# A change to a kernel

A Trainium2 kernel in raw Bass. Each change is traced through the code before it is run; then its result is given, and at the end why.

## The inputs

From the reference program:

~~~python
kernel_name = 'mk_prb_d1_jaxref_r8_a6d265'
~~~

The reference program's inputs, by name, type and shape:

~~~text
L0_attn_x: float32 [16, 256, 128]
L0_attn_Wq: float32 [128, 128]
L0_attn_bq: float32 [128]
L0_attn_Wl: float32 [128, 32]
L0_attn_bl: float32 [32]
L0_attn_Wk: float32 [32, 128]
L0_attn_bk: float32 [128]
L0_attn_Wv: float32 [32, 128]
L0_attn_bv: float32 [128]
L0_attn_Wo: float32 [128, 128]
L0_attn_bo: float32 [128]
L0_ffn_Wq: float32 [128, 256]
L0_ffn_bq: float32 [256]
L0_ffn_bn_gamma: float32 [32]
L0_ffn_bn_beta: float32 [32]
L0_ffn_sub_key0: float32 [32, 16]
L0_ffn_sub_key1: float32 [32, 16]
L0_ffn_expert_down: float32 [128, 128]
L0_ffn_expert_up: float32 [128, 128]
~~~

## The kernel

This version passes the check below. Parts that the changes do not touch are left out, as marked.

~~~python
from contextlib import ExitStack
import numpy as np
import concourse.bass as bass
from concourse import mybir
F32 = mybir.dt.float32
BF16 = mybir.dt.bfloat16
ALU = mybir.AluOpType
ACT = mybir.ActivationFunctionType
AX = mybir.AxisListType.X
P = 128
NEG = -1.0e20
C_ID, C_AVG, C_GRP = 0, 128, 256
# ... lines 13 to 22 left out
def program(nc, x, Wq, bq, Wl, bl, Wk, bk, Wv, bv, Wo, bo,
            fWq, fbq, gamma, beta, key0, key1, down, up, const, scratch, out):
    B, S, D = x.shape
    T = B * S
    NT = T // P
    CH = 512
    NC = T // CH
    TC = CH // P
    BT = S // P
    L = Wl.shape[1]
    H, DH = 16, 8
    NPAIR = H // 2
    SCALE = float(DH) ** -0.5
    VC = DH + 1
    VT = 2 * H * VC
    FH, FQ = 8, 32
    G = 2 * FH
    NK = 32
    TOP = 4
    KP = NK + TOP
    E = down.shape[0]
    TERMS = 6
    ROWS = TERMS * DH
# ... lines 46 to 48 left out
    RING = 4
    LAG = 11
# ... lines 51 to 54 left out
    with ctx:
# ... lines 56 to 60 left out
        ident = cst[:, C_ID:C_ID + P]
        ident_b = ident.bitcast(BF16).rearrange("p (n a) -> p n a", a=2)[:, :, 1]
# ... lines 63 to 66 left out
        wo_sb = sb("wo_sb", [P, D])
# ... lines 68 to 70 left out
        vecs = sb("vecs", [P, 10])
# ... lines 72 to 75 left out
        kblk = sb("kblk", [P, 8, NK])
        x_sb = sb("x_sb", [P, NT, D])
        xnT = sb("xnT", [P, T])
        gT = xnT
        st6 = sb("st6", [P, NT, 6]); mv = sb("mv", [P, NT, 2])
        ve = sb("ve", [P, NT]); sd = sb("sd", [P, NT]); rs = sb('rs', [P, NT])
        nm = ve
        eps = sb("eps", [P, 1])
        vhat = sb("vhat", [P, VC + NT * VT])
# ... lines 85 to 87 left out
        fqT = sb("fqT", [P, 2, T])
        rn_t = sb("rn_t", [P, CH]); rn = sb("rn", [P, NT, G])
        QS = sb("QS", [P, RING, NPAIR, S], BF16)
        KS = sb("KS", [P, RING, NPAIR, S], BF16)
        negm = sb("negm", [P, 2, BT, 2, NPAIR])
        mpart = sb("mpart", [P, BT, 2, 2, NPAIR], BF16)
        mT = sb("mT", [2 * H, S], BF16)
        Eb = sb("Eb", [P, 4, 2 * BT * S])
        xn_sb = Eb[:, 0, :].rearrange("p (a t d) -> p a t d", a=2, t=TC)
        sq = [Eb[:, 1 - i, :].rearrange("p (r n) -> p r n", r=2) for i in range(2)]
        q32 = Eb[:, 2, :].rearrange("p (r n) -> p r n", r=2)
        r32 = Eb[:, 3, :].rearrange("p (r n) -> p r n", r=2)
        Osb = sb("Osb", [P, 2, S])
        rden = sb("rden", [P, BT * H]); on = sb("on", [P, BT, D]); onT = sb("onT", [P, S])
        ysb = sb("ysb", [P, 2, BT, D])
        NH = BT * FH
        s_sb = sb("s_sb", [P, NH, 2, KP]); r_sb = sb("r_sb", [P, NH, KP])
        top8 = sb("top8", [P, NH, 2, 8]); top4 = sb("top4", [P, NH, 8])
        ZW = NK + 3 * TOP
        z_sb = sb("z_sb", [P, NH, ZW])
        den = sb("den", [P, NH, 2]); dinv = sb("dinv", [P, NH, 2])
        cmp = sb("cmp", [P, NH, TOP, TOP]); cm2 = sb("cm2", [P, NH, TOP, 2])
        ties = sb("ties", [P, NH, 6]); rank = sb("rank", [P, 4, NH, TOP])
        p0 = sb("p0", [P, NH, TOP]); p0s = sb("p0s", [P, NH, 2]); p0r = sb("p0r", [P, 3, NH])
# ... lines 112 to 117 stand in the diff
        psO, psM = bank[0][:, :], bank[1][:, :]
        psX = [psO, SI[1][:, 512:1024]]
        psQ, psK, psV = SJ[:, 0:512], SJ[:, 512:1024], SI[1][:, 0:512]
        psW = psQ
# ... lines 122 to 130 stand in the diff
            "ba bb bc bd bn dve_step "
            "ff sq n2 n2c n2r n2s rnT rn g g_ev "
            "si mx mh ms mt mt_ev mrow "
            "sj ex pv o_ev ct rd on onp onT "
            "fs fs_ev t8 t4 mr z ze es fd fe "
            "cmp c2 tie rk sel p0 ps p1 p2 dd fa rest "
            "pr last_pr wt wg y fin st0 st1 xb").split()
        s = {n: sem("s_" + n) for n in names}
        s_x = [sem(f"s_x{c}") for c in range(NC)]
        s_load = [sem(f"s_load{i}") for i in range(RING)]
        VSPLIT = 5
# ... lines 142 to 148 stand in the diff
            return col(v).unsqueeze(0).to_broadcast([4, FQ, 1])
        W0LOADS = [(cst[:, :], const), (wl_sb[:, :], Wl), (wkv_in[:, 0, :], Wk), (wkv_in[:, 1, :], Wv),
                   (vecs[0:L, 6:7], col(bl))]
        WLOADS = [(fwq_sb[:, :], fWq), (wq_sb[:, :], Wq), (vecs[:, 0:1], col(bq)), (vecs[:, 1:2], col(bk)),
                  (vecs[:, 7:8], col(bv)), (vecs[:, 4:5], col(fbq[0:P])), (vecs[:, 5:6], col(fbq[P:2 * P]))]
        W2LOADS = [(vecs[:, 2:3], four(gamma)), (vecs[:, 3:4], four(beta)),
                   (wo_sb[:, :], Wo), (down_sb[:, :], down), (up_sb[:, :], up),
                   (keys[:, 0, :], key0), (keys[:, 1, :], key1),
                   (bo_sb[:, :], bo.rearrange("(a n) -> a n", a=1).to_broadcast([P, D]))]
        NW0, NW, NW2 = (16 * len(w) for w in (W0LOADS, WLOADS, W2LOADS))
        NSPILL = 2 * PARTS
        NLOAD = 2 * sum(len(runs) for runs in RUNS)
        @block.sync
        def _(sp):
            for c in range(NC):
                sp.dma_start(x_sb[:, TC * c:TC * (c + 1), :], xt[:, TC * c:TC * (c + 1), :]).then_inc(s_x[c], 16)
                if c == 0:
                    for dst, src in W0LOADS:
                        sp.dma_start(dst, src).then_inc(s["w0"], 16)
                if c == 1:
                    for dst, src in WLOADS:
                        sp.dma_start(dst, src).then_inc(s["w"], 16)
            for dst, src in W2LOADS:
                sp.dma_start(dst, src).then_inc(s["w2"], 16)
            for e in range(2):
                r0 = 64 * e + ROWS
                ones = KS[r0:r0 + 2, :, :, :].rearrange("p a r n -> p (a r n)").bitcast(F32)
                sp.dma_start(ones.rearrange("p (a n) -> p a n", n=32),
                             const[0:2, C_ONE:C_END].unsqueeze(1).to_broadcast([2, RING * NPAIR * S // 64, 32])).then_inc(s["kone"], 16)
# ... lines 178 to 186 left out
            def load(b, e):
# ... lines 188 to 191 left out
                for t, dst in ((0, QS[:, b % RING]), (1, KS[:, b % RING])):
                    for term, part, length in RUNS[t]:
                        r0 = 64 * e + DH * term
                        src = scratch[t, c, NPAIR * e:NPAIR * (e + 1), part:part + length].rearrange("r a d n -> (a d) r n")
# ... lines 196 to 219 left out
        def _(act):
            A = nc.scalar.activation
            def first_part(c, t):
                nm = "qk"[t]
# ... lines 224 to 227 left out
            def second_part(c, t):
                nm = "qk"[t]
# ... lines 230 to 279 left out
            for slot in range(NSLOT):
                k = slot % 8
                if FILTER <= slot < FILTER + NC:
# ... lines 283 to 288 left out
                    A(sq[c % 2], fqT[:, :, c * CH:(c + 1) * CH], ACT.Square,
                      bias=bnv[:, 8:9], scale=bnv[:, 7:8]).then_inc(s["sq"], 1)
# ... lines 291 to 313 left out
                if k == 7 and 0 <= ba < B:
                    act.wait_ge(s["onp"], ba + 1)
                    if ba >= 1:
                        act.wait_ge(s["y"], ba)
                    A(onT[:, :], psM[:, 0:S], ACT.Identity, bias=vecs[:, 9:10]).then_inc(s["onT"], 1)
                by = (slot - LAG - 13) // 8
                if k == 0 and 0 <= by < B:
                    act.wait_ge(s["y"], by + 1)
                    if by >= 2:
                        act.wait_ge(s[f"st{by % 2}"], 16 * (by // 2))
                    A(ysb[:, by % 2, :, :].rearrange("p t d -> p (t d)"), psM[:, 0:S], ACT.Copy).then_inc(s["fin"], 1)
                n = slot - LAG
                if 0 <= n < NPAIR * B:
                    act.wait_ge(s["sj"], n + 1)
                    if n >= 4:
                        act.wait_ge(s["pv"], (n - 4) // 2 + 1)
                    elif n == 0:
# ... lines 331 to 333 left out
                    A(Eb[:, n % 4, :], SJ[:, :], ACT.Exp).then_inc(s["ex"], 1)
                if k == 0 and 0 <= b < B:
                    act.wait_ge(s["mt"], b + 1)
                    if b >= 1:
                        act.wait_ge(s["mrow"], 32 * b)
                    A(mT[:, :], psM[0:2 * H, 0:S], ACT.Copy).then_inc(s["mt_ev"], 1)
                if k == 6 and slot < NPAIR * B:
                    fb = fqT[:, :, slot // 8 * S:(slot // 8 + 1) * S]
                    A(fb, fb, ACT.Identity, bias=bnv[:, 8:9], scale=bnv[:, 7:8]).then_inc(s["ff"], 1)
                if slot == FILTER + NC:
                    act.wait_ge(s["n2r"], NC // 2)
                    A(rn_t[:, :], rn_t[:, :], ACT.Sqrt).then_inc(s["n2s"], 1)
# ... lines 346 to 351 stand in the diff
            turn = nc.tensor.transpose
            def project_qk(c):
                xc = xnT[:, c * CH:(c + 1) * CH]
                pe.wait_ge(s["xnT"], c + 1)
                if c >= 1:
                    pe.wait_ge(s["q_ev"], c)
                mm(psQ, wq_sb[:, :], xc, start=True, stop=True).then_inc(s["q"], 1)
                if c >= 1:
                    pe.wait_ge(s["k_ev"], c)
                mm(psK, wkv[:, 0, :], xc, start=True, stop=True).then_inc(s["k"], 1)
            def project_f(c):
                for r in range(2):
# ... lines 364 to 366 left out
                    mm(psF[i % 3], fwq_sb[:, r * P:(r + 1) * P], xnT[:, c * CH:(c + 1) * CH],
                       start=True, stop=True).then_inc(s["f"], 1)
            def project_v(c):
                xc = xnT[:, c * CH:(c + 1) * CH]
                if c >= 1:
                    pe.wait_ge(s["v_ev"], c)
                for t in range(TC):
                    last = mm(psV[:, t * P:(t + 1) * P], xc[:, t * P:(t + 1) * P], wkv[:, 1, :], start=True, stop=True)
                last.then_inc(s["v"], 1)
            def turn_x(c):
                pe.wait_ge(s["xn"], c + 1)
                if c >= 2:
                    pe.wait_ge(s["xnT"], c - 1)
                for t in range(TC):
                    last = turn(psX[c % 2][:, t * P:(t + 1) * P], xn_sb[:, c % 2, t, :], ident)
                last.then_inc(s["xT"], 1)
            pe.wait_ge(s["w0"], NW0)
# ... lines 384 to 407 left out
            pe.wait_ge(s["xnT"], NC)
# ... lines 409 to 412 left out
            pe.wait_ge(s["w2"], NW2)
            mm(psX[1][:, 0:E], down_sb[:, :], ident, start=True, stop=True).then_inc(s["dT"], 1)
            def si(n):
                b, pr = n // NPAIR, n % NPAIR
                if pr == 0:
                    pe.wait_ge(s_load[b % RING], 16 * NLOAD * (b // RING + 1))
                if n == 0:
                    pe.wait_ge(s["f_ev"], 2 * NC)
                elif n == 1:
                    pe.wait_ge(s["v_ev"], NC)
                    pe.wait_ge(s["downT"], 1)
                else:
                    pe.wait_ge(s["mx"], n - 1)
                for t in range(BT):
                    for e in range(2):
                        r = slice(64 * e, 64 * e + ROWS)
                        last = mm(SI[n % 2][:, (e * BT + t) * S:(e * BT + t + 1) * S],
                                  QS[r, b % RING, pr, t * P:(t + 1) * P], KS[r, b % RING, pr, :], start=True, stop=True)
                last.then_inc(s["si"], 1)
            def norms(c):
                pe.wait_ge(s["sq"], c + 1)
                if c >= 2 and c % 2 == 0:
                    pe.wait_ge(s["n2c"], c // 2)
                for r in range(2):
                    at = C_GRP + 120 - G * (c % 2) - 8 * r
                    for j in range(TC):
                        last = mm(psN[32 * j:32 * j + 32, (c // 2) * P:(c // 2 + 1) * P], cst[:, at:at + 32],
# ... lines 440 to 445 stand in the diff
                if slot == 0:
                    bn_variance()
                if slot == FILTER + NC + 1:
                    pe.wait_ge(s["n2s"], 1)
                    for t in range(NC // 2):
# ... lines 451 to 492 stand in the diff
                    norms(slot - FILTER)
                c = slot
                if c < NC:
                    if c >= 2:
                        pe.wait_ge(s["g_ev"], c - 1)
                    else:
                        pe.wait_ge(s["q_ev"], NC)
                        pe.wait_ge(s["k_ev"], NC)
                        pe.wait_ge(s["downT"], 1)
                    mm(psG[c % 2], downT[:, :], xnT[:, c * CH:(c + 1) * CH], start=True, stop=True).then_inc(s["g"], 1)
                if slot == 3:
                    pe.wait_ge(s["krep"], 1)
                    mm(psM[:, 0:NK], keys_rep[:, :, :, :].rearrange("k h a d -> k (h a d)"), cst[0:NK, 0:NK],
# ... lines 506 to 572 stand in the diff
            step = [0]
            V.memset(eps[:, :], LN_EPS).then_inc(s["eps"], 1)
            V.memset(vhat[:, VC + VSPLIT * TC * VT:], 0.0).then_inc(s["vzero2"], 1)
            dve.wait_ge(s["vzero2"], 1)
            V.memset(v_tiles(VSPLIT, NC)[:, :, DH:VC], 1.0).then_inc(s["vone"], 1)
            def chain(i):
                step[0] += 1
                i.then_inc(s["dve_step"], 1)
                dve.wait_ge(s["dve_step"], step[0])
            def q_ev(c):
                dve.wait_ge(s["q"], c + 1)
                if c == 0:
                    dve.wait_ge(s["w"], NW)
# ... lines 586 to 588 left out
                V.tensor_scalar(q32[:, 0, :], psQ, vecs[:, 0:1], SCALE, ALU.add, ALU.mult).then_inc(s["q_ev"], 1)
            def k_ev(c):
# ... lines 591 to 594 left out
                V.tensor_scalar(q32[:, 1, :], psK, vecs[:, 8:9], None, ALU.add).then_inc(s["k_ev"], 1)
            def v_rows(c):
                dve.wait_ge(s["v"], c + 1)
                if c == 0:
                    dve.wait_ge(s["vone"], 2)
                V.tensor_copy(v_tiles(c, c + 1)[:, :, 0:DH], psV.rearrange("p (n v) -> p n v", v=DH)).then_inc(s["v_ev"], 1)
# ... lines 601 to 618 left out
                V.tensor_copy(xnT[:, c * CH:(c + 1) * CH], psX[c % 2]).then_inc(s["xnT"], 1)
# ... lines 620 to 679 left out
            for slot in range(NSLOT):
                k = slot % 8
                b = slot // 8 - 1
                if slot < NPAIR * B:
                    bb, pr = slot // NPAIR, slot % NPAIR
# ... lines 685 to 687 left out
                    V.tensor_reduce(negm[:, bb % 2, :, :, pr].rearrange("p t e -> p e t"),
                                    SI[slot % 2][:, :].rearrange("p (e t j) -> p e t j", e=2, j=S),
                                    axis=AX, op=ALU.max, negate=True).then_inc(s["mx"], 1)
# ... lines 691 to 696 left out
                    V.tensor_tensor(wgT[:, :], psM[:, 0:S], gT[:, b * S:(b + 1) * S], ALU.mult).then_inc(s["wg"], 1)
                b = (slot - LAG - 10) // 8
                if k == 5 and 0 <= b < B:
                    dve.wait_ge(s["ct"], b + 1)
                    ct = psM.rearrange("p (c r) -> p c r", r=32)[:, :, 0:2 * VC].rearrange("p c (u v) -> p c u v", u=2)
# ... lines 702 to 715 left out
                if slot == FILTER + NC + 1:
# ... lines 717 to 720 left out
                    last.then_inc(s["rn"], 1)
                if k in (2, 3) and 0 <= b < B:
                    t = k - 2
                    dve.wait_ge(s["fs_ev"], 2 * b + t + 1)
                    if b >= 1:
                        dve.wait_ge(s["sel"], b)
                        dve.wait_ge(s["t4"], 2 * b)
                    for h in range(FH * t, FH * (t + 1)):
                        for a in range(2):
                            last = V.max(top8[:, h, a, :], s_sb[:, h, a, 0:NK])
                    last.then_inc(s["t8"], 1)
                if k == 6 and 0 <= b < B:
                    dve.wait_ge(s["ze"], b + 1)
                    if b >= 1:
                        dve.wait_ge(s["fa"], b)
                        dve.wait_ge(s["rest"], b)
                    V.tensor_reduce(den[:, :, :], z_sb[:, :, NK + TOP:ZW].rearrange("p h (a k) -> p h a k", a=2),
                                    axis=AX, op=ALU.add).then_inc(s["fd"], 1)
                    dve.wait_ge(s["fd"], b + 1)
                    V.reciprocal(dinv[:, :, :], den[:, :, :]).then_inc(s["fe"], 1)
                if k in (4, 5, 6, 7) and 0 <= b < B:
                    quarter = k - 4
                    t = quarter // 2
                    dve.wait_ge(s["t4"], 2 * b + t + 1)
                    if b >= 1:
                        dve.wait_ge(s["pr"], 4 * b - 2 * (1 - t))
                    for h in range(NH // 4 * quarter, NH // 4 * (quarter + 1)):
                        last = V.match_replace(r_sb[:, h, :], top4[:, h, :], s_sb[:, h, 1, :], NEG)
                    last.then_inc(s["mr"], 1)
                b = slot // 8 - 2
                if k == 0 and 0 <= b < B:
                    dve.wait_ge(s["ze"], b + 1)
# ... lines 753 to 769 stand in the diff
            TT = V.tensor_tensor
            V.memset(vhat[:, 0:VC + VSPLIT * TC * VT], 0.0).then_inc(s["vzero"], 1)
            pool.wait_ge(s["vzero"], 1)
            V.memset(v_tiles(0, VSPLIT)[:, :, DH:VC], 1.0).then_inc(s["vone"], 1)
            V.memset(s_sb[:, :, :, NK:KP], NEG)
            V.memset(top4[:, :, TOP:8], NEG).then_inc(s["pad"], 1)
            def residues(c):
                for t, nm in enumerate(("q", "k")):
                    pool.wait_ge(s["hi_" + nm], c + 1)
                    if c >= 1:
                        pool.wait_ge(s["lo_" + nm], c)
                        pool.wait_ge(s["mid_" + nm], c)
                    TT(r32[:, t, :], q32[:, t, :], parts[:, c % 2, t, 0, :], ALU.subtract).then_inc(s["r_" + nm], 1)
                pool.wait_ge(s["mid_q"], c + 1)
                TT(parts[:, c % 2, 0, 2, :], r32[:, 0, :], parts[:, c % 2, 0, 1, :], ALU.subtract).then_inc(s["lo_q"], 1)
                pool.wait_ge(s["mid_k"], c + 1)
                TT(parts[:, c % 2, 1, 2, :], r32[:, 1, :], parts[:, c % 2, 1, 1, :], ALU.subtract).then_inc(s["lo_k"], 1)
            for c in range(NC):
                residues(c)
                if c == 2:
                    pool.wait_ge(s["w2"], NW2)
                    TT(keys_sq[:, :, :], keys[:, :, :], keys[:, :, :], ALU.mult).then_inc(s["kn1"], 1)
# ... lines 792 to 794 left out
                if c == 6:
                    pool.wait_ge(s["kn5"], 1)
                    for h in range(4):
                        last = TT(keys_rep[:, h, :, :], keys[:, :, :],
                                  keys_n[:, :, 0:1].to_broadcast([NK, 2, 16]), ALU.mult)
                    last.then_inc(s["krep"], 1)
            for slot in range(NSLOT):
# ... lines 802 to 809 left out
                if k in (2, 3) and 0 <= b < B:
                    t = k - 2
                    hs = slice(FH * t, FH * (t + 1))
# ... lines 813 to 815 left out
                    V.tensor_copy(top4[:, hs, 0:TOP], top8[:, hs, 1, 0:TOP]).then_inc(s["t4"], 1)
                if k == 3 and 0 <= b < B:
# ... lines 818 to 824 left out
                    rb = rn[:, BT * b:BT * (b + 1), :].rearrange("p t (h a) -> p (t h) a", a=2)
# ... lines 826 to 831 left out
                    first = s_sb[:, :, 0, 0:TOP]
                    best = top8[:, :, 0, 0:TOP]
# ... lines 834 to 839 left out
                    V.tensor_scalar(cmp[:, :, :, :], cmp[:, :, :, :], 0.0, None, ALU.is_gt).then_inc(s["cmp"], 1)
                    pool.wait_ge(s["tie"], 2 * b + 1)
                    V.tensor_scalar(ties[:, :, :], ties[:, :, :], 0.0, None, ALU.is_equal).then_inc(s["tie"], 1)
# ... lines 843 to 845 left out
                    TT(rank[:, 0, :, :], cm2[:, :, :, 0], cm2[:, :, :, 1], ALU.add).then_inc(s["rk"], 1)
                    pool.wait_ge(s["tie"], 2 * b + 2)
                    for i, (lo, n, at) in enumerate(((1, 3, 0), (2, 2, 3), (3, 1, 5))):
                        pool.wait_ge(s["rk"], 4 * b + i + 1)
                        TT(rank[:, 0, :, lo:TOP], rank[:, 0, :, lo:TOP], ties[:, :, at:at + n], ALU.add).then_inc(s["rk"], 1)
                    pool.wait_ge(s["rk"], 4 * b + 4)
                    V.tensor_scalar(rank[:, 1, :, :], rank[:, 0, :, :], float(TOP), None, ALU.is_lt).then_inc(s["sel"], 1)
                if k == 6 and 0 <= b < B:
                    pool.wait_ge(s["ze"], b + 1)
                    pool.wait_ge(s["sel"], b + 1)
                    TT(p0[:, :, :], rank[:, 1, :, :], z_sb[:, :, NK:NK + TOP], ALU.mult).then_inc(s["p0"], 1)
                    pool.wait_ge(s["p0"], b + 1)
                    TT(p0s[:, :, :], p0[:, :, 0:2], p0[:, :, 2:4], ALU.add).then_inc(s["ps"], 1)
                    pool.wait_ge(s["ps"], b + 1)
                    TT(p0r[:, 0, :], p0s[:, :, 0], p0s[:, :, 1], ALU.add).then_inc(s["p1"], 1)
                    pool.wait_ge(s["fe"], b + 1)
                    TT(dd[:, :], dinv[:, :, 0], dinv[:, :, 1], ALU.mult).then_inc(s["dd"], 1)
                    pool.wait_ge(s["p1"], b + 1)
                    TT(p0r[:, 1, :], den[:, :, 0], p0r[:, 0, :], ALU.subtract).then_inc(s["p2"], 1)
                    pool.wait_ge(s["dd"], b + 1)
                    TT(a0[:, :, :], p0[:, :, :], dd[:, :].unsqueeze(2).to_broadcast([P, NH, TOP]), ALU.mult)\
                        .then_inc(s["fa"], 1)
                    pool.wait_ge(s["p2"], b + 1)
                    TT(p0r[:, 2, :], p0r[:, 1, :], dinv[:, :, 0], ALU.mult).then_inc(s["rest"], 1)
                bm = slot // 8
                if k == 7 and bm < B:
                    pool.wait_ge(s["mx"], NPAIR * (bm + 1))
                    if bm >= 1:
                        pool.wait_ge(s["mt"], bm)
                    most = negm[:, bm % 2, :, :, :]
                    V.tensor_copy(mpart[:, :, :, 0, :], most).then_inc(s["mh"], 1)
# ... lines 877 to 883 stand in the diff
                    if b >= 1:
                        pool.wait_ge(s["wt"], 2 * b - 1 + t)
                    hs = slice(FH * t, FH * (t + 1))
                    TT(prod[:, t, :, :, :], r_sb[:, hs, 0:NK].unsqueeze(2).to_broadcast([P, FH, TOP, NK]),
                       a0[:, hs, :].unsqueeze(3).to_broadcast([P, FH, TOP, NK]), ALU.mult).then_inc(s["pr"], 1)
                    pool.wait_ge(s["pr"], 4 * b + 2 * t + 1)
# ... lines 890 to 895 stand in the diff
BY_HEAD = ("L0_attn_Wq", "L0_attn_bq", "L0_attn_Wk", "L0_attn_bk")
def head_order(a):
    return a.reshape(-1, 2, 2, 2, 2, 8).transpose(0, 3, 1, 4, 2, 5).reshape(a.shape)
def kernel(**inputs):
    import concourse.bacc as bacc
    from concourse.bass_utils import run_bass_kernel_spmd
    nc = bacc.Bacc("TRN2", target_bir_lowering=False, num_devices=1)
    arrays, args = {}, []
    for name in NAMES:
        a = np.asarray(inputs[name])
        a = np.ascontiguousarray(head_order(a) if name in BY_HEAD else a)
        arrays[name] = a
# ... lines 908 to 915 left out
~~~

## The check

Each version is built for the chip and then run in the instruction-level simulator with its race detector on. The run must end, and the outputs must be finite and agree with the reference within bounds. A version can fail by a data race, a semaphore race, a deadlock, NaN or inf, wrong values, a read of memory that it has not written, or a refusal by the build. The simulator fills memory that was never written with NaN and refuses most reads of bytes that still belong to an earlier tile.

## Change 1, to the kernel above

~~~diff
--- before.py
+++ after.py
@@ -112,6 +112,8 @@
         dd = sb("dd", [P, NH]); a0 = sb("a0", [P, NH, TOP])
         prod = sb("prod", [P, BT, FH, TOP, NK])
         wgT = sb("wgT", [P, S])
+        s_last = fqT[:, 0, 0:NH * 2 * KP].rearrange("p (h a k) -> p h a k", a=2, k=KP)
+        wgT_last = fqT[:, 1, 0:S]
         SI = [ctx.enter_context(nc.psum_tensor(f"SI{i}", [P, 1024], F32)) for i in range(2)]
         SJ = ctx.enter_context(nc.psum_tensor("SJ", [P, 1024], F32))
         bank = [ctx.enter_context(nc.psum_tensor(f"bank{i}", [P, 512], F32)) for i in range(2)]
@@ -122,9 +124,12 @@
         psF = [SI[0][:, 0:512], SI[0][:, 512:1024], psM]
         psN = psO
         psG = [SJ[:, 0:512], SJ[:, 512:1024]]
+        psS = [SI[0][:, 0:512], SI[0][:, 512:1024]]
+        psT, psC, psP = SI[0][:, 0:S], SI[1][:, 0:512], SI[0][:, 512:512 + S]
+        psY = SJ[:, :].rearrange("p (t z) -> p t z", t=2)[:, :, 0:D]
         FILTER = 2
         names = (
-            "w0 w w2 eps stats aggr std rstd nm xn xT xnT vzero vzero2 vone kone pad "
+            "w0 w w2 eps stats aggr std rstd nm xn xT xnT vzero vzero2 vone kone pad pad2 "
             "wl wl_ev wkv wkv_ev q q_ev k k_ev v v_ev f f_ev f_st "
             "hi_q hi_k r_q r_k mid_q mid_k lo_q lo_k spill0 spill1 "
             "kn1 kn2 kn3 kn4 kn5 krep kmm kblk dT downT "
@@ -142,7 +147,11 @@
         def v_tiles(c0, c1):
             return vhat[:, VC + c0 * TC * VT:VC + c1 * TC * VT].rearrange("p (n v) -> p n v", v=2 * VC)
         block = ctx.enter_context(nc.Block())
-        NSLOT = NPAIR * B + LAG + 6
+        NSLOT = NPAIR * B
+        N0 = NSLOT - LAG
+        LB = B - 1
+        def second(n):
+            return SJ if n <= N0 else (SJ, SI[1], SI[0])[(n - N0) % 3]
         def col(v):
             return v.rearrange("(p a) -> p a", a=1)
         def four(v):
@@ -346,6 +355,53 @@
                 if k == 5 and 0 <= b < B:
                     act.wait_ge(s["z"], b + 1)
                     A(z_sb[:, :, :], z_sb[:, :, :], ACT.Exp).then_inc(s["ze"], 1)
+            def weights(n):
+                act.wait_ge(s["sj"], n + 1)
+                act.wait_ge(s["pv"], (n - 4) // 2 + 1)
+                A(Eb[:, n % 4, :], second(n)[:, :], ACT.Exp).then_inc(s["ex"], 1)
+            def last_scores(t):
+                act.wait_ge(s["fs"], 2 * LB + t + 1)
+                A(s_last[:, FH * t:FH * (t + 1), :, 0:NK].rearrange("p h a k -> p (h a) k"),
+                  psS[t].rearrange("p (g k) -> p g k", k=NK), ACT.Copy).then_inc(s["fs_ev"], 1)
+            def outputs(q):
+                act.wait_ge(s["pv"], 2 * q + 2)
+                act.wait_ge(s["ct"], q // 2)
+                A(Osb[:, q % 2, :], psO[:, (q % 2) * S:(q % 2 + 1) * S], ACT.Copy).then_inc(s["o_ev"], 1)
+            def heads_turned(b, src):
+                act.wait_ge(s["onp"], b + 1)
+                act.wait_ge(s["y"], b)
+                A(onT[:, :], src, ACT.Identity, bias=vecs[:, 9:10]).then_inc(s["onT"], 1)
+            def finished(b, src):
+                act.wait_ge(s["y"], b + 1)
+                act.wait_ge(s[f"st{b % 2}"], 16 * (b // 2))
+                A(ysb[:, b % 2, :, :], src, ACT.Copy).then_inc(s["fin"], 1)
+            in_bank = psM[:, 0:S].rearrange("p (t d) -> p t d", d=D)
+            finished(LB - 2, in_bank)
+            act.wait_ge(s["pad2"], 1)
+            last_scores(0)
+            weights(N0)
+            act.wait_ge(s["mt"], B)
+            act.wait_ge(s["mrow"], 32 * LB)
+            A(mT[:, :], psM[0:2 * H, 0:S], ACT.Copy).then_inc(s["mt_ev"], 1)
+            last_scores(1)
+            weights(N0 + 1)
+            outputs(2 * LB - 2)
+            for n in range(N0 + 2, N0 + 5):
+                weights(n)
+            outputs(2 * LB - 1)
+            weights(N0 + 5)
+            act.wait_ge(s["z"], B)
+            A(z_sb[:, :, :], z_sb[:, :, :], ACT.Exp).then_inc(s["ze"], 1)
+            for n in range(N0 + 6, N0 + 9):
+                weights(n)
+            outputs(2 * LB)
+            weights(N0 + 9)
+            heads_turned(LB - 1, psM[:, 0:S])
+            weights(N0 + 10)
+            finished(LB - 1, in_bank)
+            outputs(2 * LB + 1)
+            heads_turned(LB, psP)
+            finished(LB, psY)
         @block.tensor
         def _(pe):
             mm = nc.tensor.matmul
@@ -440,6 +496,84 @@
                                   sq[c % 2][:, r, j * P:(j + 1) * P], start=(c % 2 + r == 0), stop=(c % 2 + r == 2),
                                   tile_position=(0, 32 * j), skip_group_check=True)
                 last.then_inc(s["n2"], 1)
+            def sj(n):
+                b, pr = n // NPAIR, n % NPAIR
+                if pr == 0:
+                    pe.wait_ge(s["mrow"], 32 * (b + 1))
+                if n == 0:
+                    pe.wait_ge(s["kone"], 32)
+                    pe.wait_ge(s["g_ev"], NC)
+                elif n <= N0:
+                    pe.wait_ge(s["ex"], n)
+                elif n == N0 + 1:
+                    pe.wait_ge(s["mx"], NSLOT)
+                elif n == N0 + 2:
+                    pe.wait_ge(s["fs_ev"], 2 * B)
+                else:
+                    pe.wait_ge(s["ex"], n - 2)
+                for t in range(BT):
+                    for e in range(2):
+                        r = slice(64 * e, 64 * e + ROWS + 2)
+                        last = mm(second(n)[:, (e * BT + t) * S:(e * BT + t + 1) * S],
+                                  KS[r, b % RING, pr, t * P:(t + 1) * P],
+                                  QS[r, b % RING, pr, :], start=True, stop=True)
+                last.then_inc(s["sj"], 1)
+            def values(g):
+                b = g // 4
+                pe.wait_ge(s["ex"], 2 * g + 2)
+                q, u = g // 2, g % 2
+                if g == 0:
+                    pe.wait_ge(s["rn"], 1)
+                    pe.wait_ge(s["v_ev"], NC)
+                elif q >= 2 and u == 0:
+                    pe.wait_ge(s["o_ev"], q if 2 * g + 1 > N0 else q - 1)
+                for t in range(BT):
+                    for c in range(4):
+                        h = 8 * (q % 2) + 2 * c + u
+                        v0 = VC + (BT * b + t) * VT + 2 * VC * h - VC * u
+                        e0 = ((c % 2) * BT + t) * S
+                        last = mm(psO[32 * c:32 * c + 2 * VC, (q % 2) * S:(q % 2 + 1) * S], vhat[:, v0:v0 + 2 * VC],
+                                  Eb[:, (2 * g + c // 2) % 4, e0:e0 + S], start=(u + t == 0), stop=(u + t == BT),
+                                  tile_position=(0, 32 * c), skip_group_check=True)
+                last.then_inc(s["pv"], 1)
+            def turn_maxima(b):
+                pe.wait_ge(s["ms"], b + 1)
+                if b >= 2:
+                    pe.wait_ge(s["fin"], b - 1)
+                for t in range(BT):
+                    last = mm(psM[0:2 * H, t * P:(t + 1) * P], mpart[:, t, :, :, :].rearrange("p e a r -> p (e a r)"),
+                              ident_b, start=True, stop=True)
+                last.then_inc(s["mt"], 1)
+            def scores(b, t, dst):
+                tok = (BT * b + t) * P
+                for r in range(2):
+                    last = mm(dst[:, 256 * r:256 * (r + 1)], fqT[:, r, tok:tok + P],
+                              kblk[:, :, :].rearrange("p g k -> p (g k)"), start=True, stop=True)
+                last.then_inc(s["fs"], 1)
+            def turn_products(t, dst):
+                for h in range(FH):
+                    last = mm(dst[:, t * P:(t + 1) * P], prod[:, t, h, :, :].rearrange("p i j -> p (i j)"), ident,
+                              start=(h == 0), stop=(h == FH - 1), is_transpose=True)
+                last.then_inc(s["wt"], 1)
+            def turn_outputs(b, dst):
+                pe.wait_ge(s["o_ev"], 2 * (b + 1))
+                pe.wait_ge(s["wg"], b + 1)
+                for t in range(BT):
+                    for q in range(2):
+                        last = turn(dst[:, (2 * t + q) * P:(2 * t + q + 1) * P], Osb[:, q, t * P:(t + 1) * P], ident)
+                last.then_inc(s["ct"], 1)
+            def turn_heads(b, dst):
+                pe.wait_ge(s["on"], b + 1)
+                for t in range(BT):
+                    last = turn(dst[:, t * P:(t + 1) * P], on[:, t, :], ident)
+                last.then_inc(s["onp"], 1)
+            def finish(b):
+                pe.wait_ge(s["onT"], b + 1)
+                for t in range(BT):
+                    mm(psM[:, t * D:(t + 1) * D], onT[:, t * P:(t + 1) * P], wo_sb[:, :], start=True, stop=False)
+                    mm(psM[:, t * D:(t + 1) * D], wgT[:, t * P:(t + 1) * P], up_sb[:, :], start=False, stop=False)
+                    last = mm(psM[:, t * D:(t + 1) * D], ident, x_sb[:, BT * b + t, :], start=False, stop=True)
+                last.then_inc(s["y"], 1)
             si(0)
             for slot in range(NSLOT):
                 k = slot % 8
@@ -451,42 +585,11 @@
                         last = turn(psN[:, t * P:(t + 1) * P], rn_t[:, t * P:(t + 1) * P], ident)
                     last.then_inc(s["rnT"], 1)
                 n = slot - LAG
-                if 0 <= n < NPAIR * B:
-                    b, pr = n // NPAIR, n % NPAIR
-                    if pr == 0:
-                        pe.wait_ge(s["mrow"], 32 * (b + 1))
-                    if n >= 1:
-                        pe.wait_ge(s["ex"], n)
-                    else:
-                        pe.wait_ge(s["kone"], 32)
-                        pe.wait_ge(s["g_ev"], NC)
-                    for t in range(BT):
-                        for e in range(2):
-                            r = slice(64 * e, 64 * e + ROWS + 2)
-                            last = mm(SJ[:, (e * BT + t) * S:(e * BT + t + 1) * S],
-                                      KS[r, b % RING, pr, t * P:(t + 1) * P],
-                                      QS[r, b % RING, pr, :], start=True, stop=True)
-                    last.then_inc(s["sj"], 1)
+                if n >= 0:
+                    sj(n)
                 m = slot - LAG - 3
-                if m >= 0 and m % 2 == 0 and m // 2 < 4 * B:
-                    g = m // 2
-                    b = g // 4
-                    pe.wait_ge(s["ex"], 2 * g + 2)
-                    q, u = g // 2, g % 2
-                    if g == 0:
-                        pe.wait_ge(s["rn"], 1)
-                        pe.wait_ge(s["v_ev"], NC)
-                    elif q >= 2 and u == 0:
-                        pe.wait_ge(s["o_ev"], q - 1)
-                    for t in range(BT):
-                        for c in range(4):
-                            h = 8 * (q % 2) + 2 * c + u
-                            v0 = VC + (BT * b + t) * VT + 2 * VC * h - VC * u
-                            e0 = ((c % 2) * BT + t) * S
-                            last = mm(psO[32 * c:32 * c + 2 * VC, (q % 2) * S:(q % 2 + 1) * S], vhat[:, v0:v0 + 2 * VC],
-                                      Eb[:, (2 * g + c // 2) % 4, e0:e0 + S], start=(u + t == 0), stop=(u + t == BT),
-                                      tile_position=(0, 32 * c), skip_group_check=True)
-                    last.then_inc(s["pv"], 1)
+                if m >= 0 and m % 2 == 0:
+                    values(m // 2)
                 if slot < NPAIR * B - 1:
                     si(slot + 1)
                 if FILTER <= slot < FILTER + NC:
@@ -506,67 +609,79 @@
                        start=True, stop=True).then_inc(s["kmm"], 1)
                 b = slot // 8 - 1
                 if k == 0 and 0 <= b < B:
-                    pe.wait_ge(s["ms"], b + 1)
-                    if b >= 2:
-                        pe.wait_ge(s["fin"], b - 1)
-                    for t in range(BT):
-                        last = mm(psM[0:2 * H, t * P:(t + 1) * P], mpart[:, t, :, :, :].rearrange("p e a r -> p (e a r)"),
-                                  ident_b, start=True, stop=True)
-                    last.then_inc(s["mt"], 1)
+                    turn_maxima(b)
                 if k in (1, 2) and 0 <= b < B:
-                    t = k - 1
-                    if b == 0 and t == 0:
+                    if b == 0 and k == 1:
                         pe.wait_ge(s["kblk"], 1)
-                    if t == 0:
+                    if k == 1:
                         pe.wait_ge(s["mt_ev"], b + 1)
                         pe.wait_ge(s["ff"], b + 1)
                     else:
                         pe.wait_ge(s["fs_ev"], 2 * b + 1)
-                    tok = (BT * b + t) * P
-                    for r in range(2):
-                        last = mm(psM[:, 256 * r:256 * (r + 1)], fqT[:, r, tok:tok + P],
-                                  kblk[:, :, :].rearrange("p g k -> p (g k)"), start=True, stop=True)
-                    last.then_inc(s["fs"], 1)
+                    scores(b, k - 1, psM)
                 b = (slot - LAG - 8) // 8
                 if k in (3, 4) and 0 <= b < B:
                     t = k - 3
-                    if b < B - 1 or t == 0:
-                        pe.wait_ge(s["pr"], 4 * b + 2 * t + 2)
-                    else:
-                        pe.wait_ge(s["last_pr"], 2)
+                    pe.wait_ge(s["pr"], 4 * b + 2 * t + 2)
                     if t == 0:
-                        if b + 1 < B:
-                            pe.wait_ge(s["fs_ev"], 2 * (b + 2))
-                        else:
-                            pe.wait_ge(s["fin"], b)
-                    for h in range(FH):
-                        last = mm(psM[:, t * P:(t + 1) * P], prod[:, t, h, :, :].rearrange("p i j -> p (i j)"), ident,
-                                  start=(h == 0), stop=(h == FH - 1), is_transpose=True)
-                    last.then_inc(s["wt"], 1)
+                        pe.wait_ge(s["fs_ev"], 2 * (b + 2))
+                    turn_products(t, psM)
                 b = (slot - LAG - 10) // 8
                 if k == 5 and 0 <= b < B:
-                    pe.wait_ge(s["o_ev"], 2 * (b + 1))
-                    pe.wait_ge(s["wg"], b + 1)
-                    for t in range(BT):
-                        for q in range(2):
-                            last = turn(psM[:, (2 * t + q) * P:(2 * t + q + 1) * P], Osb[:, q, t * P:(t + 1) * P], ident)
-                    last.then_inc(s["ct"], 1)
+                    turn_outputs(b, psM)
                 b = (slot - LAG - 11) // 8
                 if k == 6 and 0 <= b < B:
-                    pe.wait_ge(s["on"], b + 1)
-                    for t in range(BT):
-                        last = turn(psM[:, t * P:(t + 1) * P], on[:, t, :], ident)
-                    last.then_inc(s["onp"], 1)
+                    turn_heads(b, psM)
                 b = (slot - LAG - 12) // 8
                 if k == 7 and 0 <= b < B:
-                    pe.wait_ge(s["onT"], b + 1)
                     if b == 0:
                         pe.wait_ge(s["xb"], 4)
-                    for t in range(BT):
-                        mm(psM[:, t * D:(t + 1) * D], onT[:, t * P:(t + 1) * P], wo_sb[:, :], start=True, stop=False)
-                        mm(psM[:, t * D:(t + 1) * D], wgT[:, t * P:(t + 1) * P], up_sb[:, :], start=False, stop=False)
-                        last = mm(psM[:, t * D:(t + 1) * D], ident, x_sb[:, BT * b + t, :], start=False, stop=True)
-                    last.then_inc(s["y"], 1)
+                    finish(b)
+            pe.wait_ge(s["mx"], NSLOT - 1)
+            pe.wait_ge(s["ff"], B)
+            for t in range(BT):
+                scores(LB, t, psS[t])
+            sj(N0)
+            turn_maxima(LB)
+            values(4 * LB - 3)
+            sj(N0 + 1)
+            sj(N0 + 2)
+            values(4 * LB - 2)
+            pe.wait_ge(s["mt_ev"], B)
+            pe.wait_ge(s["pr"], 4 * LB - 2)
+            turn_products(0, psM)
+            sj(N0 + 3)
+            sj(N0 + 4)
+            sj(N0 + 5)
+            values(4 * LB - 1)
+            pe.wait_ge(s["pr"], 4 * LB)
+            turn_products(1, psM)
+            sj(N0 + 6)
+            turn_outputs(LB - 1, psM)
+            values(4 * LB)
+            sj(N0 + 7)
+            sj(N0 + 8)
+            values(4 * LB + 1)
+            sj(N0 + 9)
+            turn_heads(LB - 1, psM)
+            sj(N0 + 10)
+            values(4 * LB + 2)
+            finish(LB - 1)
+            pe.wait_ge(s["ex"], N0 + 9)
+            pe.wait_ge(s["last_pr"], 2)
+            turn_products(0, psT)
+            values(4 * LB + 3)
+            pe.wait_ge(s["last_pr"], 4)
+            turn_products(1, psT)
+            turn_outputs(LB, psC)
+            for t in range(BT):
+                mm(psY[:, t, :], wgT_last[:, t * P:(t + 1) * P], up_sb[:, :], start=True, stop=False)
+                mm(psY[:, t, :], ident, x_sb[:, BT * LB + t, :], start=False, stop=False)
+            turn_heads(LB, psP)
+            pe.wait_ge(s["onT"], B)
+            for t in range(BT):
+                last = mm(psY[:, t, :], onT[:, t * P:(t + 1) * P], wo_sb[:, :], start=False, stop=True)
+            last.then_inc(s["y"], 1)
         @block.vector
         def _(dve):
             V = nc.vector
@@ -753,17 +868,83 @@
                     dve.wait_ge(s["mr"], 4 * b + 4)
                     V.scalar_tensor_tensor(r_sb[:, :, 0:NK], r_sb[:, :, 0:NK], NEG, z_sb[:, :, 0:NK],
                                            ALU.is_equal, ALU.mult).then_inc(s["es"], 1)
-                if k == 1 and b == B - 1:
-                    dve.wait_ge(s["fa"], B)
-                    dve.wait_ge(s["es"], B)
-                    dve.wait_ge(s["wt"], 2 * b)
-                    V.tensor_tensor(prod[:, 1, :, :, :], r_sb[:, FH:NH, 0:NK].unsqueeze(2).to_broadcast([P, FH, TOP, NK]),
-                                    a0[:, FH:NH, :].unsqueeze(3).to_broadcast([P, FH, TOP, NK]), ALU.mult)\
-                        .then_inc(s["last_pr"], 1)
-                    dve.wait_ge(s["last_pr"], 1)
-                    dve.wait_ge(s["rest"], B)
-                    lastx = prod[:, 1, :, TOP - 1, NK - 1]
-                    V.tensor_tensor(lastx, lastx, p0r[:, 2, FH:NH], ALU.add).then_inc(s["last_pr"], 1)
+            def gated(b, src, dst):
+                dve.wait_ge(s["wt"], 2 * (b + 1))
+                V.tensor_tensor(dst[:, :], src, gT[:, b * S:(b + 1) * S], ALU.mult).then_inc(s["wg"], 1)
+            def normalised(b, src):
+                dve.wait_ge(s["ct"], b + 1)
+                ct = src.rearrange("p (c r) -> p c r", r=32)[:, :, 0:2 * VC].rearrange("p c (u v) -> p c u v", u=2)
+                dve.wait_ge(s["onp"], b)
+                V.reciprocal(rden[:, :].rearrange("p (c u) -> p c u", u=2), ct[:, :, :, DH]).then_inc(s["rd"], 1)
+                dve.wait_ge(s["rd"], b + 1)
+                V.tensor_tensor(on[:, :, :].rearrange("p t (c u v) -> p (t c) u v", u=2, v=DH), ct[:, :, :, 0:DH],
+                                rden[:, :].rearrange("p (c u) -> p c u", u=2).unsqueeze(3).to_broadcast([P, BT * H // 2, 2, DH]),
+                                ALU.mult).then_inc(s["on"], 1)
+            def second_half(b):
+                dve.wait_ge(s["ze"], b + 1)
+                dve.wait_ge(s["mr"], 4 * b + 4)
+                V.scalar_tensor_tensor(r_sb[:, :, 0:NK], r_sb[:, :, 0:NK], NEG, z_sb[:, :, 0:NK],
+                                       ALU.is_equal, ALU.mult).then_inc(s["es"], 1)
+            second_half(LB - 1)
+            dve.wait_ge(s["sel"], LB)
+            dve.wait_ge(s["t4"], 2 * LB)
+            for t in range(2):
+                dve.wait_ge(s["fs_ev"], 2 * LB + t + 1)
+                for h in range(FH * t, FH * (t + 1)):
+                    for a in range(2):
+                        last = V.max(top8[:, h, a, :], s_last[:, h, a, 0:NK])
+                last.then_inc(s["t8"], 1)
+            for t in range(2):
+                dve.wait_ge(s["t4"], 2 * LB + t + 1)
+                dve.wait_ge(s["pr"], 4 * LB - 2 * (1 - t))
+                for h in range(FH * t, FH * (t + 1)):
+                    last = V.match_replace(r_sb[:, h, :], top4[:, h, :], s_last[:, h, 1, :], NEG)
+                last.then_inc(s["mr"], 2)
+            dve.wait_ge(s["y"], LB - 1)
+            gated(LB - 1, psM[:, 0:S], wgT)
+            first = s_last[:, :, 0, 0:TOP]
+            best = top8[:, :, 0, 0:TOP]
+            dve.wait_ge(s["t8"], 2 * B)
+            V.tensor_tensor(cmp[:, :, :, :], best.unsqueeze(2).to_broadcast([P, NH, TOP, TOP]),
+                            first.unsqueeze(3).to_broadcast([P, NH, TOP, TOP]), ALU.subtract).then_inc(s["cmp"], 1)
+            V.tensor_tensor(ties[:, :, 0:3], first[:, :, 1:4], first[:, :, 0:3], ALU.subtract)
+            V.tensor_tensor(ties[:, :, 3:5], first[:, :, 2:4], first[:, :, 0:2], ALU.subtract)
+            V.tensor_tensor(ties[:, :, 5:6], first[:, :, 3:4], first[:, :, 0:1], ALU.subtract).then_inc(s["tie"], 1)
+            dve.wait_ge(s["cmp"], 2 * LB + 1)
+            V.tensor_scalar(cmp[:, :, :, :], cmp[:, :, :, :], 0.0, None, ALU.is_gt).then_inc(s["cmp"], 1)
+            dve.wait_ge(s["tie"], 2 * LB + 1)
+            V.tensor_scalar(ties[:, :, :], ties[:, :, :], 0.0, None, ALU.is_equal).then_inc(s["tie"], 1)
+            dve.wait_ge(s["cmp"], 2 * LB + 2)
+            V.tensor_tensor(cm2[:, :, :, :], cmp[:, :, :, 0:2], cmp[:, :, :, 2:4], ALU.add).then_inc(s["c2"], 1)
+            dve.wait_ge(s["c2"], LB + 1)
+            V.tensor_tensor(rank[:, 0, :, :], cm2[:, :, :, 0], cm2[:, :, :, 1], ALU.add).then_inc(s["rk"], 1)
+            dve.wait_ge(s["tie"], 2 * LB + 2)
+            for i, (lo, n, at) in enumerate(((1, 3, 0), (2, 2, 3), (3, 1, 5))):
+                dve.wait_ge(s["rk"], 4 * LB + i + 1)
+                V.tensor_tensor(rank[:, 0, :, lo:TOP], rank[:, 0, :, lo:TOP], ties[:, :, at:at + n], ALU.add).then_inc(s["rk"], 1)
+            dve.wait_ge(s["rk"], 4 * LB + 4)
+            V.tensor_scalar(rank[:, 1, :, :], rank[:, 0, :, :], float(TOP), None, ALU.is_lt).then_inc(s["sel"], 1)
+            second_half(LB)
+            dve.wait_ge(s["fa"], LB)
+            dve.wait_ge(s["rest"], LB)
+            V.tensor_reduce(den[:, :, :], z_sb[:, :, NK + TOP:ZW].rearrange("p h (a k) -> p h a k", a=2),
+                            axis=AX, op=ALU.add).then_inc(s["fd"], 1)
+            dve.wait_ge(s["fd"], B)
+            V.reciprocal(dinv[:, :, :], den[:, :, :]).then_inc(s["fe"], 1)
+            normalised(LB - 1, psM)
+            dve.wait_ge(s["fa"], B)
+            dve.wait_ge(s["es"], B)
+            dve.wait_ge(s["wt"], 2 * LB)
+            for t in range(2):
+                hs = slice(FH * t, FH * (t + 1))
+                V.tensor_tensor(prod[:, t, :, :, :], r_sb[:, hs, 0:NK].unsqueeze(2).to_broadcast([P, FH, TOP, NK]),
+                                a0[:, hs, :].unsqueeze(3).to_broadcast([P, FH, TOP, NK]), ALU.mult).then_inc(s["last_pr"], 1)
+                dve.wait_ge(s["last_pr"], 2 * t + 1)
+                dve.wait_ge(s["rest"], B)
+                lastx = prod[:, t, :, TOP - 1, NK - 1]
+                V.tensor_tensor(lastx, lastx, p0r[:, 2, hs], ALU.add).then_inc(s["last_pr"], 1)
+            gated(LB, psT, wgT_last)
+            normalised(LB, psC)
         @block.gpsimd
         def _(pool):
             V = nc.gpsimd
@@ -877,7 +1058,7 @@
                     pool.wait_ge(s["mh"], bm + 1)
                     TT(mpart[:, :, :, 1, :], most, mpart[:, :, :, 0, :], ALU.subtract).then_inc(s["ms"], 1)
                 b = slot // 8 - 2
-                if k in (0, 1) and 0 <= b < B and not (b == B - 1 and k == 1):
+                if k in (0, 1) and 0 <= b < B:
                     t = k
                     pool.wait_ge(s["fa"], b + 1)
                     pool.wait_ge(s["es"], b + 1)
@@ -890,6 +1071,50 @@
                     pool.wait_ge(s["rest"], b + 1)
                     lastx = prod[:, t, :, TOP - 1, NK - 1]
                     TT(lastx, lastx, p0r[:, 2, hs], ALU.add).then_inc(s["pr"], 1)
+                if slot == 68:
+                    pool.wait_ge(s["fs"], 10)
+                    V.memset(s_last[:, :, :, NK:KP], NEG).then_inc(s["pad2"], 1)
+            b = LB
+            for t in range(2):
+                hs = slice(FH * t, FH * (t + 1))
+                if t == 0:
+                    pool.wait_ge(s["fa"], b)
+                    pool.wait_ge(s["es"], b)
+                pool.wait_ge(s["wt"], 2 * b - 3 + t)
+                TT(prod[:, t, :, :, :], r_sb[:, hs, 0:NK].unsqueeze(2).to_broadcast([P, FH, TOP, NK]),
+                   a0[:, hs, :].unsqueeze(3).to_broadcast([P, FH, TOP, NK]), ALU.mult).then_inc(s["pr"], 1)
+                pool.wait_ge(s["pr"], 4 * b - 3 + 2 * t)
+                pool.wait_ge(s["rest"], b)
+                lastx = prod[:, t, :, TOP - 1, NK - 1]
+                TT(lastx, lastx, p0r[:, 2, hs], ALU.add).then_inc(s["pr"], 1)
+                pool.wait_ge(s["t8"], 2 * b + t + 1)
+                pool.wait_ge(s["mr"], 4 * b)
+                V.tensor_copy(top4[:, hs, 0:TOP], top8[:, hs, 1, 0:TOP]).then_inc(s["t4"], 1)
+            pool.wait_ge(s["fs_ev"], 2 * b + 2)
+            pool.wait_ge(s["fd"], b)
+            pool.wait_ge(s["p0"], b)
+            rb = rn[:, BT * b:BT * (b + 1), :].rearrange("p t (h a) -> p (t h) a", a=2)
+            def each(a, n):
+                return rb[:, :, a:a + 1].to_broadcast([P, NH, n])
+            TT(z_sb[:, :, NK:NK + TOP], s_last[:, :, 0, 0:TOP], each(0, TOP), ALU.mult)
+            TT(z_sb[:, :, NK + TOP:NK + 2 * TOP], top8[:, :, 0, 0:TOP], each(0, TOP), ALU.mult)
+            TT(z_sb[:, :, NK + 2 * TOP:ZW], top8[:, :, 1, 0:TOP], each(1, TOP), ALU.mult)
+            TT(z_sb[:, :, 0:NK], s_last[:, :, 1, 0:NK], each(1, NK), ALU.mult).then_inc(s["z"], 1)
+            pool.wait_ge(s["ze"], b + 1)
+            pool.wait_ge(s["sel"], b + 1)
+            TT(p0[:, :, :], rank[:, 1, :, :], z_sb[:, :, NK:NK + TOP], ALU.mult).then_inc(s["p0"], 1)
+            pool.wait_ge(s["p0"], b + 1)
+            TT(p0s[:, :, :], p0[:, :, 0:2], p0[:, :, 2:4], ALU.add).then_inc(s["ps"], 1)
+            pool.wait_ge(s["ps"], b + 1)
+            TT(p0r[:, 0, :], p0s[:, :, 0], p0s[:, :, 1], ALU.add).then_inc(s["p1"], 1)
+            pool.wait_ge(s["fe"], b + 1)
+            TT(dd[:, :], dinv[:, :, 0], dinv[:, :, 1], ALU.mult).then_inc(s["dd"], 1)
+            pool.wait_ge(s["p1"], b + 1)
+            TT(p0r[:, 1, :], den[:, :, 0], p0r[:, 0, :], ALU.subtract).then_inc(s["p2"], 1)
+            pool.wait_ge(s["dd"], b + 1)
+            TT(a0[:, :, :], p0[:, :, :], dd[:, :].unsqueeze(2).to_broadcast([P, NH, TOP]), ALU.mult).then_inc(s["fa"], 1)
+            pool.wait_ge(s["p2"], b + 1)
+            TT(p0r[:, 2, :], p0r[:, 1, :], dinv[:, :, 0], ALU.mult).then_inc(s["rest"], 1)
 NAMES = ["L0_attn_x", "L0_attn_Wq", "L0_attn_bq", "L0_attn_Wl", "L0_attn_bl", "L0_attn_Wk", "L0_attn_bk",
          "L0_attn_Wv", "L0_attn_bv", "L0_attn_Wo", "L0_attn_bo", "L0_ffn_Wq", "L0_ffn_bq", "L0_ffn_bn_gamma",
          "L0_ffn_bn_beta", "L0_ffn_sub_key0", "L0_ffn_sub_key1", "L0_ffn_expert_down", "L0_ffn_expert_up"]
~~~

### Trace

1. Hunks in order.
 - Buffers: `s_last` and `wgT_last` are views of `fqT`.
 - PSUM views: `psS`, `psT` and `psP` in SI[0], `psC` in SI[1], `psY` in SJ. `pad2` is a new semaphore.
 - `NSLOT` loses its `LAG + 6`; `N0`, `LB` and `second(n)` are new.
 - ACT: a straight-line tail with `weights`, `last_scores`, `outputs`, `heads_turned`, `finished`.
 - PE: loop bodies become functions (`sj`, `values`, and so on), followed by a tail.
 - DVE: the old `last_pr` block goes and a tail for batches LB-1 and LB comes.
 - Pool: the exclusion in the `pr` condition goes; a memset at slot 68 and a tail come.

2. Sizes. `bn_variance`-era code takes `rn_t` as 512 columns in NC//2 blocks of 128, so NC = 8 and T = 4096. `psM[:, 0:S]` with four 128-blocks in `turn_outputs` gives BT = 2, S = 256, B = 16. Then NSLOT = 128 (145 before), N0 = 117, LB = 15.

3. Is any PE work lost when the loop stops at slot 127? In the loop, `sj` reaches n = 116, `values` reaches g = 56 (slot 126), maxima and scores reach b = 14, and products, outputs, heads and finish reach b = 13. The tail has sj 117..127, values 57..63, maxima and scores 15, and products, outputs, heads and finish for 14 and 15. Complete. On ACT, `by` = 12 at slot 120, and the tail does 13, 14, 15; weights 117..127 are all there. DVE `es` reaches 13 and the tail does 14 and 15. Pool `pr` reaches batch 13; the tail does 14, and `last_pr` does 15. The SP lines and ACT's loop form of `o_ev` are left out.

4. Does `s_last` overwrite live `fqT`? It has 16*2*36 = 1152 columns, inside batches 0 to 4. `pool.wait_ge(s["fs"], 10)` means both score matmuls of those five batches are done. ACT writes after `pad2`; DVE reads after `fs_ev`, which carries the pads with it. `wgT_last` is columns 0:256 of row 1, read by batch 0 only. Closed.

5. Are counts on shared semaphores still single-valued? `mr` rises by 2 twice, 4 in all for the batch. `cmp`, `tie`, `rk` and `sel` move from Pool to DVE for batch 15. DVE first waits `s["sel"], LB`, which Pool gives after its last `rk`, so the increments do not interleave. DVE's write of `rank[:, 1]` against Pool's `p0` of batch 14: DVE has waited t4 >= 31, which Pool gives after its wait fa >= 15. Ordered.

6. SI and SJ reuse. Scores 15 write SI[0] after mx >= 127, so n = 126 has been read. `second` gives 118 SI[1], 119 SI[0], 120 SJ, and so on by threes. 118 waits mx 128; 119 waits fs_ev 32; 120 waits ex 118, so 117 has left SJ. `psT` waits ex >= 126, and the last SI[0] user is 125. `psC` and `psY` follow values(63), which waits ex 128. All closed.

7. psM in the tail. turn_maxima(15) waits fin >= 14, given by `finished(LB - 2, in_bank)`. Products 14 wait mt_ev 16. turn_outputs(14) waits wg 15; turn_heads(14) waits on 15; finish(14) waits onT 15. Closed by these waits.

8. psO. `values` writes one half of the bank, `outputs` reads one half. The Trainium skill's page on PSUM says that two engines on one bank and quadrant collide even at disjoint columns, and that guarding must be by bank × quadrant. So does each first `values` of q wait for the ACT read of q-1, in the other half? The line is `o_ev, q if 2 * g + 1 > N0 else q - 1`; q-1 covers only outputs up to q-2.

9. In the loop, values(2q) stands at slot 4q+14, right after `sj(4q+3)`, which waits ex >= 4q+3. If ACT reads q-1 by slot 4q+13, before exp 4q+2, that wait carries the order. ACT's placement is unseen, but this is how q-1 can suffice there.

10. Tail, g = 58: q = 29, u = 0, 2g+1 = 117, and 117 > 117 is false. So values(58) waits o_ev >= 28 (outputs 0..27) and ex >= 118 (exp 117). Before it on PE, sj(118) waits mx 128 and sj(119) waits fs_ev 32. Neither waits on ex, so the carrier of step 9 is gone.

11. ACT order there: `last_scores(1)`, `weights(N0 + 1)`, `outputs(2 * LB - 2)`. outputs(28) waits pv >= 58, given by values(57), and ct >= 14, given in the loop. It reads psO columns 0:256 on all partitions. values(58) writes columns 256:512 in all four quadrants. Does any line order the two? fs_ev 32 precedes outputs(28) on ACT by one whole exp; no PE wait up to values(58) reaches past it. None closes it.

12. Can they meet in time? After fs_ev 32, PE runs sj(119), four 256-column matmuls of about 0.1 µs each, then eight matmuls for values(58). ACT runs exp 118 over 1024 columns, about 1.0 µs, then outputs(28). Start of the read falls near the end of the writes, so an overlap is likely.

13. The other firsts: g = 60 and 62 have 121 and 125 above 117, so they wait o_ev 30 and 31, which covers the previous half. values(59) follows sj(122), which waits ex 120, so exp 119 and with it outputs(28) is done. Only g = 58 is open.

14. Deadlock: sj(122) precedes turn_outputs(14), which needs outputs(29) after weights(121). turn_heads(14) needs DVE's `ze` 16, given after weights(122), whose sj is issued earlier. No cycle in the printed lines.

15. Weighing: work, counts and aliases hold. The one open place is psO at values(58) against outputs(28), an unordered PE write and ACT read of one bank. The columns are disjoint, so it counts only if the check orders by bank, which the stated PSUM bank conflict covers. Forecast: a data race on bank 0.

Verdict before the run: it fails with a data race (chance of passing: 36 in 100).

### Result

The version failed with a data race.

~~~text
PsumBankConflict: PSUM bank conflict (core 0): PE WRITE(bank0) and the earlier Activation READ(bank0) both use PSUM bank 6, partitions 0-31, and nothing orders them: the earlier instruction is Activation instruction #367 and engine PE is only synchronized with Activation instructions through #365.
Prior Instruction I-1487 : ACT Activation wait:S[s_ct]>=14 out=[dt.float32@Osb_set:[[512, 128], [1, 256]]] in=[dt.float32@bank0_set:[[512, 128], [1, 256]], 0, 1, 0] func=ActivationFunctionType.Copy  update:S[s_o_ev]++1
Current Instruction I-4302 :  PE Matmult wait:S[s_o_ev]>=28 out=[dt.float32@bank0_set+256:[[512, 18], [1, 256]]] in=[dt.float32@Eb_set:[[4096, 128], [1, 256]], dt.float32@vhat_set+8217:[[9225, 128], [1, 18]]] start_tensor_calc=True stop_tensor_calc=False tile_size=(128, 32) tile_position=(0, 0) 
~~~

## Trying a fix

Steps 10 and 11 found this: I-1487, Activation #367, is outputs(28), and I-4302 is a matmul of values(58) with its wait s_o_ev>=28. Activation #365 matches last_scores(1), so fs_ev carries no further. The repair must make g = 58 wait for 29 reads; step 13 clears its neighbours.

~~~diff
--- before.py
+++ after.py
@@ -527,5 +527,5 @@
                     pe.wait_ge(s["v_ev"], NC)
                 elif q >= 2 and u == 0:
-                    pe.wait_ge(s["o_ev"], q if 2 * g + 1 > N0 else q - 1)
+                    pe.wait_ge(s["o_ev"], q if 2 * g + 1 >= N0 else q - 1)
                 for t in range(BT):
                     for c in range(4):
~~~

With 117 >= 117 true, values(58) waits o_ev >= 29, which outputs(28) gives. That read needs pv 58 from values(57), ct 14 from the loop, and exp 118, whose scores sj(118) stand earlier on PE, so no cycle forms. Only g = 58 changes; 60 and 62 already had the stronger wait. The remaining risk is a later fault in the long tails, hidden by this stop, or a loop read whose lines are left out. Chance of passing: 82 in 100.

The patched version passed the check.

The run confirms that one more awaited read, `o_ev` 29 at `values(58)`, closes the conflict, and that the tails build and end without a cycle or a second fault; the patched version was not run on a chip. This cures the fault. It orders `values(58)` after `outputs(28)`, and so also after exp 118, which stands before that read on ACT. The rest of the change is kept.

## Why change 1 failed

The rule that decides the case is in the message and on the Trainium skill's page on PSUM: two engines must be ordered per bank and quadrant, even at disjoint columns. In the passing kernel `pe.wait_ge(s["ex"], n)` stood before every `SJ` group after the first, with 119 before `values(58)`. That it covered `outputs(28)` is only likely, since ACT's loop lines are left out.

That page reports `PSUM_COLLISION` and wrong reads when such accesses overlap, so a run of the failing version on the chip could end with that error and wrong values (not run).

The trace in hindsight. The forecast before the first run was right: a data race on bank 0. Steps 8, 10 and 11 decided it and hold. The result settles step 15's doubt: the check orders by bank although the columns are disjoint. The pass of the patched version also supports step 13's "Only g = 58 is open" and step 14's finding of no cycle. Step 9's account of the loop rested on left-out ACT lines, and step 12's overlap on estimated times that no run shows.

To carry over. When a loop's tail is unrolled and a per-slot wait is replaced, recompute each boundary condition at the first tail trip, and check that any two accesses by different engines to one PSUM bank and quadrant are still ordered, directly or through earlier waits, even when their columns are disjoint.
